# A change to a kernel

A Trainium2 kernel in raw Bass. Each change is traced through the code before it is run; then its result is given, and at the end why.

## The kernel

This version passes the check below. Parts that the changes do not touch are left out, as marked.

~~~python
from contextlib import ExitStack
import concourse.bass as bass
from concourse import mybir
F32 = mybir.dt.float32
F32R = mybir.dt.float32r
I32 = mybir.dt.int32
ALU = mybir.AluOpType
ACT = mybir.ActivationFunctionType
AX = mybir.AxisListType
P = 128
EPS = 1e-5
SBUF_START = 16512
def perceiver_layer(nc, x, ctx, WQ, WK, WV, WO, bO, q_w, q_b, k_w, k_b, v_w, v_b, l_w, l_b,
                    w_gate, w_up, w_down, out):
    NB, SQ, D = x.shape
    SL = ctx.shape[1]
    HD = WQ.shape[1]
    KD = D // P
    NT = HD // P
    DH = P // 2
    TOK = NB * SQ
    NI = TOK // P
    G = NB * NT
    JF = SL // P
    JR = SL - JF * P
    NJ = JF + 1
    NC = 4
    CW = (SL - 1) // NC
    SLP = NC * CW + 2
    HID = w_gate.shape[0]
    NM = HID // P
    SCALE = float(DH) ** -0.5
    assert NC * CW + 1 == SL and CW % 2 == 0 and SQ == DH and 0 < JR < P and NT == 8
    GROUPS = [(0, 4), (4, 8), (8, 12), (12, NJ)]
    CTG = [(0, 2), (2, 4), (4, 6), (6, 8), (8, 10), (10, 11), (11, 12), (12, NJ)]
    NG, NCT = len(GROUPS), len(CTG)
    RING = NT * NG + NCT
    CT_STEP = NT - 2
    place = [SBUF_START]
    def sb(name, shape, dt=F32, at=None):
        n = 4
        for s in shape[1:]:
            n *= s
        n = (n + 31) // 32 * 32
        if at is None:
            at = place[0]
            place[0] += n
        return nc.alloc_sbuf_tensor_at(name, shape, dt, offset=at)
    ident = sb("ident", [P, P])
    xs = sb("xs", [P, NI, D])
    bo_row = sb("bo_row", [P, D])
    lb_row = sb("lb_row", [P, D])
    vb_row = sb("vb_row", [P, HD])
    qb_col = sb("qb_col", [P, NT])
    kb_col = sb("kb_col", [P, NT])
    stats = sb("stats", [P, NI, 6])
    meanvar = sb("meanvar", [P, NI, 2])
    veps = sb("veps", [P, NI])
    std = sb("std", [P, NI])
    rstd = sb("rstd", [P, NI])
    rowmax = sb("rowmax", [P, 2])
    negmax = sb("negmax", [P, 2])
    expsum = sb("expsum", [P, 2])
    rowsum = sb("rowsum", [P, 2])
    rinv = sb("rinv", [P, 2])
    warm = sb("warm", [P, 8])
    colmax = sb("colmax", [P, 2, 2 * NT])
    colsum = sb("colsum", [P, 2, 2 * NT])
    colinv = sb("colinv", [P, 2, 2 * NT])
    xn = sb("xn", [P, NI, D])
    xnT = sb("xnT", [P, KD, TOK])
    heads_at = place[0]
    headsT = sb("headsT", [P, NT, TOK])
    WQs = sb("WQs", [P, KD, HD], at=heads_at)
    WKs = sb("WKs", [P, KD, HD], at=heads_at + 4 * KD * HD)
    WVs = sb("WVs", [P, KD, HD])
    wo_at = place[0]
    WKT = sb("WKT", [P, NT, D])
    WOs = sb("WOs", [P, NT, D], at=wo_at)
    qbd_at = place[0]
    qbd = sb("qbd", [P, NT, NB, P])
    work_at = place[0]
    ctxT = sb("ctxT", [P, 2, KD, SLP], F32R)
    probs = sb("probs", [P, SL])
    probsT = sb("probsT", [P, 2, NJ, P], F32R)
    qp = sb("qp", [P, 2, KD, P], F32R)
    o_lo = sb("o_lo", [P, D])
    o_sb = sb("o_sb", [P, D])
    oT = sb("oT", [P, KD, P])
    raw_at = place[0]
    raw = sb("raw", [P, NJ, D])
    ctxs_at = place[0]
    ctxs = sb("ctxs", [P, 2, NJ, 2, D], F32R)
    assert place[0] <= nc.sbuf_usable_end, place[0]
    nat = [sb(f"nat{n}", [P, NT, D] if n < 3 else [P, KD, HD], at=raw_at + n * 4 * HD * KD) for n in range(4)]
    assert raw_at + 4 * 4 * HD * KD <= ctxs_at + 4 * NJ * 2 * D
    wT = [sb(f"wT{n}", [P, KD, HD] if n < 3 else [P, NT, D], at=qbd_at + n * 4 * HD * KD) for n in range(4)]
    FB = 4 * NM * D
# ... lines 99 to 102 left out
    kT2 = sb("kT2", [P, NT, TOK], at=work_at + 4 * NT * NB * P)
    assert work_at + 4 * NT * (NB * P + TOK) <= raw_at
    s1_at = ctxs_at + 4 * NJ * 2 * D
    v2 = sb("v2", [P, NI, HD], at=s1_at)
    att = sb("att", [P, 2, 2 * NT, SQ], at=s1_at + 4 * NI * HD)
    assert s1_at + 4 * (NI * HD + 4 * NT * SQ) <= place[0]
    hT = sb("hT", [P, NM, TOK], at=qbd_at)
    gs = sb("gs", [P, 2, TOK], at=qbd_at + 4 * NM * TOK)
# ... lines 111 to 113 left out
    def row(v, n):
        return v.rearrange("(a n) -> a n", a=1).broadcast_to([P, n])
    with ExitStack() as es:
        ps = es.enter_context(nc.psum_tensor("ps", [P, 8, 512], F32))
        SC, TP, ACC, MISC = 0, 4, 6, 7
        QB = [SC, SC + 1, SC + 2, SC + 3, SC, SC + 1, ACC, TP + 1]
        XT = [TP, TP, SC]
        def sem(name):
            return es.enter_context(nc.semaphore(name))
        x_loaded, wq_loaded, wk_loaded, wv_loaded = [sem(f"x_loaded{i}") for i in range(NI)], sem("wq_loaded"), sem("wk_loaded"), sem("wv_loaded")
# ... lines 124 to 127 left out
        ln_stats, ln_mv, ln_veps, ln_std, ln_rstd, ln_done = (
            sem("ln_stats"), sem("ln_mv"), sem("ln_veps"), sem("ln_std"), sem("ln_rstd"), sem("ln_done"))
# ... lines 130 to 132 left out
        ring_filled, ring_hi, ring_freed = sem("ring_filled"), sem("ring_hi"), sem("ring_freed")
        scores_filled, row_max, neg_max, exp_done, sum_done, rinv_ready = (
            sem("scores_filled"), sem("row_max"), sem("neg_max"), sem("exp_done"), sem("sum_done"), sem("rinv_ready"))
# ... lines 136 to 148 left out
        CORD = (1, 2, 3, 0)
        block = es.enter_context(nc.Block())
        def ct_base(b):
            return 0 if isinstance(b, int) and b == 0 else b * RING - NG
        def t_base(b, t, last):
            return NCT + b * RING + t * NG + (NCT if t > CT_STEP and not last else 0)
        def ring_bank(n):
            return TP + n % 2
        def wt_dest(n):
            if n < 16:
                w, c = wT[n // 4], n % 4
            else:
                w, c = fT[(n - 16) // 3], (n - 16) % 3
            return w[:].rearrange("p a b -> p (a b)")[:, c * 512:(c + 1) * 512]
        def wt_bank(n):
            return n % 8 if n < 16 else 4 + n % 4
        def batches(eng, step):
            for t in range(NT):
                step(0, t, True, False)
            with eng.Fori(1, NB - 1) as b:
                for t in range(NT):
                    step(b, t, False, False)
            for t in range(NT):
                step(NB - 1, t, False, True)
        @block.sync
        def _(sp):
            def load_raw(b):
                sp.dma_start(raw[:, 0:JF, :], ctx[b, 0:JF * P, :].rearrange("(p j) d -> p j d", j=JF)
                             ).then_inc(raw_loaded, 16)
                sp.dma_start(raw[0:JR, JF, :], ctx[b, JF * P:SL, :]).then_inc(raw_loaded, 16)
            for i in range(NI):
                sp.dma_start(xs[:, i, :], x_tok[:, i, :]).then_inc(x_loaded[i], 16)
            sp.dma_start(WQs[:], WQ.rearrange("(k p) n -> p k n", p=P)).then_inc(wq_loaded, 16)
            load_raw(0)
            sp.dma_start(WVs[:], WV.rearrange("(k p) n -> p k n", p=P)).then_inc(wv_loaded, 16)
            sp.wait_ge(ring_filled, NCT)
            sp.wait_ge(ctx_ready, 1)
            load_raw(1)
            with sp.Fori(2, NB) as b:
                sp.wait_ge(ring_filled, ct_base(b - 1) + NCT)
                sp.wait_ge(ctx_ready, b)
                load_raw(b)
            sp.wait_ge(ring_filled, ct_base(NB - 1) + NCT)
            sp.wait_ge(ctx_ready, NB)
            sp.wait_ge(av_filled, NT * (NB - 1))
# ... lines 194 to 202 left out
            for i in range(NI):
                sp.wait_ge(x_ready, 2 * NI + i + 1)
                sp.dma_start(out_tok[:, i, :], xs[:, i, :]).then_inc(stored, 16)
            sp.wait_ge(stored, 16 * NI)
        @block.gpsimd
        def _(pool):
            pool.memset(ident[:], 0.0).then_inc(ident_zeroed, 1)
            pool.wait_ge(ident_zeroed, 1)
            pool.affine_select(out=ident[:], in_=ident[:], compare_op=ALU.not_equal, fill=1.0, base=0,
                               pattern=[[-1, P]], channel_multiplier=1).then_inc(ident_ready, 1)
            pool.memset(ctxT[:, :, :, SL:SLP].bitcast(F32), 0.0).then_inc(pads_zeroed, 1)
            for half in range(2):
                lo, hi = half * DH, half * DH + DH
# ... lines 216 to 254 left out
            for n in range(3):
                pool.tensor_scalar(fnat[n], fint[n][:], 1.0 / 127.0, None, ALU.mult).then_inc(f_scaled, 1)
        @block.scalar
        def _(act):
# ... lines 259 to 265 left out
            def table(func, n):
                act.wait_ge(ident_ready, 1)
                act.activation(warm[:, n:n + 1], ident[:, 0:1], func)
            def ln_sqrt(n, i):
                act.wait_ge(ln_veps, NI * n + i + 1)
                act.activation(std[:, i:i + 1], veps[:, i:i + 1], ACT.Sqrt).then_inc(ln_std, 1)
            def xnT_copy(n):
                act.wait_ge(xnT_filled, 2 * n + 1)
                act.activation(xnT[:, 0, :], ps[:, XT[n], :], ACT.Copy).then_inc(xnT_lo_copied, 1)
# ... lines 275 to 277 left out
            for c in range(4):
                act.wait_ge(wkT_filled, c + 1)
                act.activation(WKT[:, 2 * c:2 * c + 2, :].rearrange("p t d -> p (t d)"), ps[:, SC + c, :], ACT.Copy
                               ).then_inc(wkT_copied, 1)
            xnT_copy(0)
            def q_copy(t):
                act.wait_ge(q_filled, t + 1)
                act.activation(qbd[0:DH, t, :, 0:DH], ps[0:DH, QB[t], :].rearrange("p (b q) -> p b q", q=SQ),
                               ACT.Copy).then_inc(q_low, 1)
            def ct_hi(b, i):
                j0, j1 = CTG[i]
                w = (j1 - j0) * P if j1 < NJ else JR
                act.wait_ge(ring_filled, ct_base(b) + i + 1)
                src = ps[:, ring_bank(i), :].rearrange("p (k n) -> p k n", k=KD)[:, :, 0:w]
                act.activation(ctxT[:, 0, :, j0 * P:j0 * P + w], src, ACT.Copy).then_inc(ring_hi, 1)
            def t_hi(b, t, i, last):
                j0, j1 = GROUPS[i]
                rows = P if j1 < NJ else JR
                act.wait_ge(ring_filled, t_base(b, t, last) + i + 1)
                act.activation(probsT[0:rows, 0, j0:j1, :].rearrange("p j n -> p (j n)"),
                               ps[0:rows, ring_bank(i), 0:(j1 - j0) * P], ACT.Copy).then_inc(ring_hi, 1)
            def qp_split_hi(g):
                act.wait_ge(qp_filled, g + 1)
                act.activation(qp[:, 0, :, :].rearrange("p k n -> p (k n)"), ps[:, MISC, 0:D], ACT.Copy
                               ).then_inc(qp_hi, 1)
            def exps(g, par):
                act.wait_ge(neg_max, g + 1)
                act.activation(probs[:, 0:NC * CW].rearrange("p (c n) -> p c n", c=NC), ps[:, SC:SC + NC, 0:CW],
                               ACT.Exp, bias=negmax[:, par:par + 1], scale=SCALE, accum_out=expsum[:, par:par + 1])
                act.activation(probs[:, SL - 1:SL], ps[:, SC + NC - 1, CW:CW + 1], ACT.Exp,
                               bias=negmax[:, par:par + 1], scale=SCALE).then_inc(exp_done, 1)
            def o_scale_lo(g, par):
                act.wait_ge(av_filled, g + 1)
                act.wait_ge(rinv_ready, g + 1)
                act.wait_ge(o_ready, g)
                act.activation(o_lo[:], ps[:, ACC, D:2 * D], ACT.Copy, scale=rinv[:, par:par + 1]
                               ).then_inc(olo_ready, 1)
            def ot_copy(g):
                act.wait_ge(ot_filled, g + 1)
                act.activation(oT[:].rearrange("p k n -> p (k n)"), ps[:, MISC, 0:D], ACT.Copy).then_inc(ot_copied, 1)
            def heads_low(b, t, g):
                act.wait_ge(vp_filled, g + 1)
                act.activation(headsT[0:DH, t, bass.ds(b * SQ, SQ)], ps[0:DH, MISC, 0:DH], ACT.Copy).then_inc(vp_low, 1)
            act.wait_ge(qbd_zeroed, 2)
            q_copy(0)
            for i in range(NCT):
                if i % 2 == 0:
                    q_copy(i // 2 + 1)
                ct_hi(0, i)
            qp_split_hi(0)
            q_copy(5)
            table(ACT.Exp, 1)
            qp_split_hi(1)
            exps(0, 0)
            for t in range(6, NT):
                q_copy(t)
            def step(b, t, first, last):
                g = b * NT + t
                before = not (first and t == 0)
                pb, pt = (b, t - 1) if t else (b - 1, NT - 1)
                if before:
                    o_scale_lo(g - 1, (t + 1) % 2)
                t_hi(b, t, 0, last)
                t_hi(b, t, 1, last)
                if before:
                    ot_copy(g - 1)
                t_hi(b, t, 2, last)
                t_hi(b, t, 3, last)
                if before:
                    heads_low(pb, pt, g - 1)
                ct = t == CT_STEP and not last
                if not (last and t >= NT - 2):
                    qp_split_hi(g + 2)
                for i in range(2 if ct else 0):
                    ct_hi(b + 1, i)
                if not (last and t == NT - 1):
                    exps(g + 1, (t + 1) % 2)
                for i in range(2, NCT if ct else 0):
                    ct_hi(b + 1, i)
            batches(act, step)
            o_scale_lo(G - 1, (NT - 1) % 2)
            ot_copy(G - 1)
            heads_low(NB - 1, NT - 1, G - 1)
            def wt_copy(n, dst):
                act.wait_ge(wt_filled, n + 1)
                act.activation(dst, ps[:, wt_bank(n), :], ACT.Copy).then_inc(wt_act, 1)
            table(ACT.Sqrt, 2)
            for n in range(0, 16, 2):
                wt_copy(n, wt_dest(n))
            for i in range(NI):
                ln_sqrt(1, i)
            xnT_copy(1)
            table(ACT.Exp, 3)
            act.wait_ge(q2_zeroed, 2)
            for t in range(NT):
                act.wait_ge(p_filled, t + 1)
                act.activation(q2[0:DH, t, :, 0:DH], ps[0:DH, t % 4, :].rearrange("p (b q) -> p b q", q=SQ),
                               ACT.Identity, bias=qb_col[0:DH, t:t + 1]).then_inc(p_act, 1)
            for t in range(NT):
                act.wait_ge(p_filled, NT + t + 1)
                act.activation(kT2[:, t, :], ps[:, t % 4, :], ACT.Identity, bias=kb_col[:, t:t + 1]
                               ).then_inc(p_act, 1)
            def heads2_low(i):
                for n, c in enumerate(CORD):
                    act.wait_ge(c_filled, 4 * i + n + 1)
                    b = 2 * i + c // 2
                    t0 = (c % 2) * 4
                    act.activation(headsT[0:DH, t0:t0 + 4, b * SQ:(b + 1) * SQ],
                                   ps[0:DH, 4 + c, :].rearrange("p (t n) -> p t n", n=P)[:, :, 0:DH],
                                   ACT.Copy).then_inc(c_low, 1)
            def soft_exp(i):
                act.wait_ge(s_shifted, i + 1)
                act.activation(att[:, i % 2, :, :], att[:, i % 2, :, :], ACT.Exp, scale=SCALE).then_inc(s_exp, 1)
            for n in range(16, 18):
                wt_copy(n, wt_dest(n))
# ... lines 393 to 417 left out
        def _(dve):
            def layer_norm(n, i, loads, value):
                m = NI * n + i + 1
                dve.wait_ge(loads, value)
                dve.bn_stats(stats[:, i, :], xs[:, i, :]).then_inc(ln_stats, 1)
                dve.wait_ge(ln_stats, m)
                dve.bn_aggr(meanvar[:, i, :], stats[:, i, :]).then_inc(ln_mv, 1)
                dve.wait_ge(ln_mv, m)
                dve.tensor_scalar(veps[:, i:i + 1], meanvar[:, i, 1:2], EPS, None, ALU.add).then_inc(ln_veps, 1)
                dve.wait_ge(ln_std, m)
                dve.reciprocal(rstd[:, i:i + 1], std[:, i:i + 1]).then_inc(ln_rstd, 1)
                dve.wait_ge(ln_rstd, m)
                dve.tensor_scalar(xn[:, i, :], xs[:, i, :], meanvar[:, i, 0:1], rstd[:, i:i + 1],
                                  ALU.subtract, ALU.mult).then_inc(ln_done, 1)
            def xnT_copy(n):
                dve.wait_ge(xnT_filled, 2 * n + 2)
                dve.tensor_copy(xnT[:, 1, :], ps[:, XT[n] + 1, :]).then_inc(xnT_hi_copied, 1)
            for i in range(NI):
                layer_norm(0, i, x_loaded[i], 16)
            xnT_copy(0)
            def q_copy(t):
                dve.wait_ge(q_filled, t + 1)
                dve.tensor_copy(qbd[DH:P, t, :, DH:P], ps[DH:P, QB[t], :].rearrange("p (b q) -> p b q", q=SQ)
                                ).then_inc(q_high, 1)
            def ct_lo(b, i):
                j0, j1 = CTG[i]
                w = (j1 - j0) * P if j1 < NJ else JR
                dve.wait_ge(ring_hi, ct_base(b) + i + 1)
                src = ps[:, ring_bank(i), :].rearrange("p (k n) -> p k n", k=KD)[:, :, 0:w]
                dve.tensor_tensor(ctxT[:, 1, :, j0 * P:j0 * P + w], src,
                                  ctxT[:, 0, :, j0 * P:j0 * P + w].bitcast(F32), ALU.subtract).then_inc(ring_freed, 1)
            def t_lo(b, t, i, last):
                j0, j1 = GROUPS[i]
                rows = P if j1 < NJ else JR
                dve.wait_ge(ring_hi, t_base(b, t, last) + i + 1)
                dve.tensor_tensor(probsT[0:rows, 1, j0:j1, :].rearrange("p j n -> p (j n)"),
                                  ps[0:rows, ring_bank(i), 0:(j1 - j0) * P],
                                  probsT[0:rows, 0, j0:j1, :].rearrange("p j n -> p (j n)").bitcast(F32),
                                  ALU.subtract).then_inc(ring_freed, 1)
            def qp_split_lo(g):
                dve.wait_ge(qp_hi, g + 1)
                dve.tensor_tensor(qp[:, 1, :, :].rearrange("p k n -> p (k n)"), ps[:, MISC, 0:D],
                                  qp[:, 0, :, :].rearrange("p k n -> p (k n)").bitcast(F32), ALU.subtract
                                  ).then_inc(qp_ready, 1)
            def maxima(g, par):
                dve.wait_ge(scores_filled, g + 1)
                dve.tensor_reduce(rowmax[:, par:par + 1], ps[:, SC:SC + NC, 0:CW], AX.XY, ALU.max).then_inc(row_max, 1)
                dve.wait_ge(row_max, g + 1)
                dve.tensor_scalar(negmax[:, par:par + 1], rowmax[:, par:par + 1], ps[:, SC + NC - 1, CW:CW + 1],
                                  -SCALE, ALU.max, ALU.mult).then_inc(neg_max, 1)
            def sums(g, par):
                dve.wait_ge(exp_done, g + 1)
                dve.tensor_tensor(rowsum[:, par:par + 1], expsum[:, par:par + 1], probs[:, SL - 1:SL], ALU.add
                                  ).then_inc(sum_done, 1)
                dve.wait_ge(sum_done, g + 1)
                dve.reciprocal(rinv[:, par:par + 1], rowsum[:, par:par + 1]).then_inc(rinv_ready, 1)
            def o_finish(g, par):
                dve.wait_ge(rinv_ready, g + 1)
                dve.wait_ge(olo_ready, g + 1)
                dve.scalar_tensor_tensor(out=o_sb[:], in0=ps[:, ACC, 0:D], scalar=rinv[:, par:par + 1], in1=o_lo[:],
                                         op0=ALU.mult, op1=ALU.add).then_inc(o_ready, 1)
            def heads_high(b, t, g):
                dve.wait_ge(vp_filled, g + 1)
                dve.tensor_copy(headsT[DH:P, t, bass.ds(b * SQ, SQ)], ps[DH:P, MISC, DH:P]).then_inc(vp_high, 1)
            dve.wait_ge(qbd_zeroed, 2)
            q_copy(0)
            for i in range(NCT):
                if i % 2 == 0:
                    q_copy(i // 2 + 1)
                ct_lo(0, i)
            qp_split_lo(0)
            q_copy(5)
            maxima(0, 0)
            qp_split_lo(1)
            for t in range(6, NT):
                q_copy(t)
            sums(0, 0)
            def step(b, t, first, last):
                g = b * NT + t
                before = not (first and t == 0)
                pb, pt = (b, t - 1) if t else (b - 1, NT - 1)
                if before:
                    o_finish(g - 1, (t + 1) % 2)
                for i in range(NG):
                    t_lo(b, t, i, last)
                if before:
                    heads_high(pb, pt, g - 1)
                ct = t == CT_STEP and not last
                if not (last and t == NT - 1):
                    maxima(g + 1, (t + 1) % 2)
                if not (last and t >= NT - 2):
                    qp_split_lo(g + 2)
                for i in range(2 if ct else 0):
                    ct_lo(b + 1, i)
                if not (last and t == NT - 1):
                    sums(g + 1, (t + 1) % 2)
                for i in range(2, NCT if ct else 0):
                    ct_lo(b + 1, i)
            batches(dve, step)
            o_finish(G - 1, (NT - 1) % 2)
            heads_high(NB - 1, NT - 1, G - 1)
            def wt_copy(n, dst):
                dve.wait_ge(wt_filled, n + 1)
                dve.tensor_copy(dst, ps[:, wt_bank(n), :]).then_inc(wt_dve, 1)
            def add_bias(n, bias):
                dve.wait_ge(rows_loaded, 16 * 5)
                for i in range(NI):
                    dve.tensor_tensor(xs[:, i, :], xs[:, i, :], bias[:], ALU.add).then_inc(xb_ready, 1)
                dve.wait_ge(xb_ready, NI * (n + 1))
            def add_y(n, i, bank):
                dve.wait_ge(y_filled, NI * n + i + 1)
                dve.tensor_tensor(xs[:, i, :], ps[:, bank, 0:D], xs[:, i, :], ALU.add).then_inc(x_ready, 1)
            for n in range(1, 16, 2):
                wt_copy(n, wt_dest(n))
            add_bias(0, bo_row)
            for i in range(NI):
                add_y(0, i, i)
                layer_norm(1, i, x_ready, i + 1)
            xnT_copy(1)
            dve.wait_ge(q2_zeroed, 2)
            for t in range(NT):
                dve.wait_ge(p_filled, t + 1)
                dve.tensor_scalar(q2[DH:P, t, :, DH:P], ps[DH:P, t % 4, :].rearrange("p (b q) -> p b q", q=SQ),
                                  qb_col[DH:P, t:t + 1], None, ALU.add).then_inc(p_dve, 1)
            for n in range(2 * NI):
                i, c = n // 2, n % 2
                dve.wait_ge(p_filled, 2 * NT + n + 1)
                dve.tensor_tensor(v2[:, i, c * 512:(c + 1) * 512], ps[:, 4 + n % 4, :],
                                  vb_row[:, c * 512:(c + 1) * 512], ALU.add).then_inc(p_dve, 1)
            add_bias(1, lb_row)
            def soft_shift(i):
                bank = 2 * (i % 2)
                sc = ps[:, bank:bank + 2, :].rearrange("p c (h q) -> p (c h) q", q=SQ)
                dve.wait_ge(s_filled, i + 1)
                dve.tensor_reduce(colmax[:, i % 2, :], sc, AX.X, ALU.max).then_inc(col_max, 1)
                dve.wait_ge(col_max, i + 1)
                if i >= 2:
                    dve.wait_ge(c_filled, 4 * (i - 1))
                dve.tensor_tensor(att[:, i % 2, :, :], sc, colmax[:, i % 2, :].unsqueeze(2).broadcast_to([P, 2 * NT, SQ]),
                                  ALU.subtract).then_inc(s_shifted, 1)
            def soft_norm(i):
                dve.wait_ge(s_exp, i + 1)
                dve.tensor_reduce(colsum[:, i % 2, :], att[:, i % 2, :, :], AX.X, ALU.add).then_inc(col_sum, 1)
                dve.wait_ge(col_sum, i + 1)
                dve.reciprocal(colinv[:, i % 2, :], colsum[:, i % 2, :]).then_inc(col_inv, 1)
                dve.wait_ge(col_inv, i + 1)
                dve.tensor_tensor(att[:, i % 2, :, :], att[:, i % 2, :, :],
                                  colinv[:, i % 2, :].unsqueeze(2).broadcast_to([P, 2 * NT, SQ]), ALU.mult).then_inc(att_ready, 1)
            def heads2_high(i):
                for n, c in enumerate(CORD):
                    dve.wait_ge(c_filled, 4 * i + n + 1)
                    b = 2 * i + c // 2
                    t0 = (c % 2) * 4
                    dve.tensor_copy(headsT[DH:P, t0:t0 + 4, b * SQ:(b + 1) * SQ],
                                    ps[DH:P, 4 + c, :].rearrange("p (t n) -> p t n", n=P)[:, :, DH:P]
                                    ).then_inc(c_high, 1)
# ... lines 574 to 600 left out
        def _(pe):
            def transpose_xn(n, i):
                pe.wait_ge(ln_done, NI * n + i + 1)
                for k in range(KD):
                    ins = pe.transpose(ps[:, XT[n] + k, i * P:(i + 1) * P], xn[:, i, k * P:(k + 1) * P], ident[:])
                    if i == NI - 1:
                        ins.then_inc(xnT_filled, 1)
            pe.wait_ge(ident_ready, 1)
            pe.wait_ge(wk_loaded, 16)
            for t in range(NT):
                for k in range(KD):
                    c = (t % 2) * D + k * P
                    ins = pe.transpose(ps[:, SC + t // 2, c:c + P], WKs[:, k, t * P:(t + 1) * P], ident[:])
                if t % 2:
                    ins.then_inc(wkT_filled, 1)
# ... lines 616 to 620 left out
            def project_q(t):
                if t < 4:
                    pe.wait_ge(wkT_copied, t + 1)
                elif t < 6:
                    pe.wait_ge(q_low, t - 3)
                    pe.wait_ge(q_high, t - 3)
                for k in range(KD):
                    ins = pe.matmul(ps[:, QB[t], :], WQs[:, k, t * P:(t + 1) * P], xnT[:, k, :],
                                    start=(k == 0), stop=(k == KD - 1))
                ins.then_inc(q_filled, 1)
            def ctx_transposes(b, i):
                j0, j1 = CTG[i]
                n = ct_base(b) + i
                if not (isinstance(b, int) and b == 0 and i < 2):
                    pe.wait_ge(ring_freed, n - 1)
                for k in range(KD):
                    for j in range(j0, j1):
                        r = P if j < JF else JR
                        c = k * 2 * P + (j - j0) * P
                        ins = pe.transpose(ps[:, ring_bank(i), c:c + r], raw[0:r, j, k * P:(k + 1) * P],
                                           ident[0:r, 0:r])
                ins.then_inc(ring_filled, 1)
            def probs_transposes(b, t, i, last):
                j0, j1 = GROUPS[i]
                pe.wait_ge(ring_freed, t_base(b, t, last) + i - 1)
                for j in range(j0, j1):
                    r = P if j < JF else JR
                    c = (j - j0) * P
                    ins = pe.transpose(ps[0:r, ring_bank(i), c:c + P], probs[:, j * P:j * P + r], ident[:])
                ins.then_inc(ring_filled, 1)
            def q_by_wk(b, t, g):
                for k in range(KD):
                    ins = pe.matmul(ps[:, MISC, k * P:(k + 1) * P], WKT[:, t, k * P:(k + 1) * P], qbd[:, t, b, :],
                                    start=True, stop=True)
                ins.then_inc(qp_filled, 1)
            def scores_part(part):
                order = [(k, a, c) for k in range(KD) for a, c in ((0, 0), (0, 1), (1, 0))]
                runs = [(r, n) for r in range(len(order)) for n in range(NC)]
                for r, n in runs[6 * part:6 * part + 6]:
                    k, a, c = order[r]
                    w = CW if n < NC - 1 else CW + 2
                    ins = pe.matmul(ps[:, SC + n, 0:w], qp[:, a, k, :], ctxT[:, c, k, n * CW:n * CW + w],
                                    start=(r == 0), stop=(r == len(order) - 1))
                if part == 3:
                    ins.then_inc(scores_filled, 1)
            def o_transposes(g):
                pe.wait_ge(o_ready, g + 1)
                for k in range(KD):
                    ins = pe.transpose(ps[:, MISC, k * P:(k + 1) * P], o_sb[:, k * P:(k + 1) * P], ident[:])
                ins.then_inc(ot_filled, 1)
            def by_wv(t, g):
                pe.wait_ge(ot_copied, g + 1)
                for k in range(KD):
                    ins = pe.matmul(ps[:, MISC, 0:P], WVs[:, k, t * P:(t + 1) * P], oT[:, k, :],
                                    start=(k == 0), stop=(k == KD - 1))
                ins.then_inc(vp_filled, 1)
            project_q(0)
            for i in range(NCT):
                if i % 2 == 0:
                    project_q(i // 2 + 1)
                    pe.wait_ge(raw_loaded, 32)
                ctx_transposes(0, i)
            pe.wait_ge(q_low, 1)
            pe.wait_ge(q_high, 1)
            q_by_wk(0, 0, 0)
            project_q(5)
            pe.wait_ge(q_low, 6)
            pe.wait_ge(q_high, 6)
            pe.wait_ge(pads_zeroed, 1)
            pe.wait_ge(ring_freed, NCT)
            pe.wait_ge(qp_ready, 1)
            for part in range(4):
                scores_part(part)
            q_by_wk(0, 1, 1)
            for t in range(6, NT):
                project_q(t)
            pe.wait_ge(q_low, NT)
            pe.wait_ge(q_high, NT)
            pe.wait_ge(wv_loaded, 16)
            def step(b, t, first, last):
                g = b * NT + t
                before = not (first and t == 0)
                after = not (last and t == NT - 1)
                ct = t == CT_STEP and not last
                pt = t - 1 if t else NT - 1
                pe.wait_ge(exp_done, g + 1)
                if after:
                    pe.wait_ge(qp_ready, g + 2)
                    if t == NT - 1:
                        pe.wait_ge(ring_freed, ct_base(b + 1) + NCT)
                for i in range(NG):
                    probs_transposes(b, t, i, last)
                    if i == 2 and before:
                        pe.wait_ge(qp_ready, g + 2 if after else g + 1)
                        o_transposes(g - 1)
                    if after:
                        scores_part(i)
                if before:
                    by_wv(pt, g - 1)
                if before:
                    pe.wait_ge(o_ready, g)
                pe.wait_ge(ctx_ready, b + 1)
                cti = 0
                for j in range(NJ):
                    if ct and (j < 2 or j >= 7):
                        if j == 0:
                            pe.wait_ge(raw_loaded, 32 * b + 64)
                        ctx_transposes(b + 1, cti)
                        cti += 1
                    r = P if j < JF else JR
                    for i, (j0, j1) in enumerate(GROUPS):
                        if j == j0:
                            pe.wait_ge(ring_freed, t_base(b, t, last) + i + 1)
                    pe.matmul(ps[:, ACC, :], probsT[0:r, 0, j, :],
                              ctxs[0:r, b % 2, j, :, :].rearrange("p a d -> p (a d)"), start=(j == 0), stop=False)
                    ins = pe.matmul(ps[:, ACC, 0:D], probsT[0:r, 1, j, :], ctxs[0:r, b % 2, j, 0, :],
                                    start=False, stop=(j == NJ - 1))
                    if j == 2 and not (last and t >= NT - 2):
                        nb, nt = (b, t + 2) if t < NT - 2 else (b + 1, t + 2 - NT)
                        if before:
                            pe.wait_ge(vp_low, g)
                            pe.wait_ge(vp_high, g)
                        else:
                            pe.wait_ge(qp_ready, g + 2)
                        q_by_wk(nb, nt, g + 2)
                ins.then_inc(av_filled, 1)
                assert cti == (NCT if ct else 0)
            batches(pe, step)
            pe.wait_ge(vp_low, G - 1)
            pe.wait_ge(vp_high, G - 1)
            o_transposes(G - 1)
            by_wv(NT - 1, G - 1)
            def weight_transposes(n, pieces):
                if 8 <= n < 16:
                    s = wt_dve if n % 2 else wt_act
                    pe.wait_ge(s, (n - 8) // 2 + 1)
                elif n >= 20:
                    pe.wait_ge(wt_act, 8 + n - 19)
                for c, piece in enumerate(pieces):
                    ins = pe.transpose(ps[:, wt_bank(n), c * P:(c + 1) * P], piece, ident[:])
                ins.then_inc(wt_filled, 1)
            pe.wait_ge(vp_low, G)
# ... lines 763 to 771 left out
            def project(src, w, i, bank):
                for t in range(NT):
                    ins = pe.matmul(ps[:, bank, 0:D], src[:, t, i * P:(i + 1) * P], w[:, t, :],
                                    start=(t == 0), stop=(t == NT - 1))
                ins.then_inc(y_filled, 1)
# ... lines 777 to 806 left out
            def self_scores(i):
                if i >= 2:
                    pe.wait_ge(s_shifted, i - 1)
                for t in range(NT):
                    bank = 2 * (i % 2) + t // 4
                    for e in range(2):
                        lo = e * SQ
                        ins = pe.matmul(ps[lo:lo + SQ, bank, (t % 4) * P:(t % 4 + 1) * P],
                                        kT2[:, t, i * P + lo:i * P + lo + SQ], q2[:, t, 2 * i + e, :],
                                        start=True, stop=True)
                ins.then_inc(s_filled, 1)
# ... lines 818 to 853 left out
            def gate_up(m):
                if m >= 2:
                    pe.wait_ge(h_ready, m - 1)
                for u in range(2):
                    for k in range(KD):
                        ins = pe.matmul(ps[:, 2 * (m % 2) + u, :], fT[u][:, k, m * P:(m + 1) * P], xnT[:, k, :],
                                        start=(k == 0), stop=(k == KD - 1))
                    ins.then_inc(g_filled, 1)
            def down(m):
                pe.wait_ge(h_ready, m + 1)
                for i in range(NI):
                    ins = pe.matmul(ps[:, 4 + i, 0:D], hT[:, m, i * P:(i + 1) * P], fT[2][:, m, :],
                                    start=(m == 0), stop=(m == NM - 1))
                    if m == NM - 1:
                        ins.then_inc(y_filled, 1)
# ... lines 869 to 873 left out
_INS = ['x', 'ctx_1024', 'L0_xattn_WQ', 'L0_xattn_WK', 'L0_xattn_WV', 'L0_xattn_WO', 'L0_xattn_bO',
        'L0_attn_q_w', 'L0_attn_q_b', 'L0_attn_k_w', 'L0_attn_k_b', 'L0_attn_v_w', 'L0_attn_v_b',
        'L0_attn_l_w', 'L0_attn_l_b', 'L0_ffn_w_gate', 'L0_ffn_w_up', 'L0_ffn_w_down']
_OUTS = [((8, 64, 256), 'float32')]
def kernel(**inputs):
# ... lines 879 to 884 left out
    for name in _INS:
        a = _np.ascontiguousarray(inputs[name])
        arrays[f"in_{name}_dram"] = a
        args.append(nc.dram_tensor(f"in_{name}_dram", a.shape, _mybir.dt.from_np(a.dtype), kind="ExternalInput").ap())
    for i, (shape, dtype) in enumerate(_OUTS):
        dt = _mybir.dt.from_np(_np.dtype(dtype))
        args.append(nc.dram_tensor(f"out_{i}_dram", shape, dt, kind="ExternalOutput").ap())
# ... lines 892 to 895 left out
~~~

## The check

Each version is built for the chip and then run in the instruction-level simulator with its race detector on. The run must end, and the outputs must be finite and agree with the reference within bounds. A version can fail by a data race, a semaphore race, a deadlock, NaN or inf, wrong values, a read of memory that it has not written, or a refusal by the build. The simulator fills memory that was never written with NaN and refuses most reads of bytes that still belong to an earlier tile.

## Change 1, to the kernel above

~~~diff
--- before.py
+++ after.py
@@ -26,6 +26,7 @@
     NJ = JF + 1
     NC = 4
     CW = (SL - 1) // NC
+    CL = (NC - 1) * CW
     SLP = NC * CW + 2
     HID = w_gate.shape[0]
     NM = HID // P
@@ -36,6 +37,10 @@
     NG, NCT = len(GROUPS), len(CTG)
     RING = NT * NG + NCT
     CT_STEP = NT - 2
+    CT_AT = (0, 1, 4, 7, 10)
+    CT_EARLY = len(CT_AT)
+    CT_NEED = [next(i for i, c in enumerate(CTG) if c[1] * P >= min((n + 1) * CW + 2 * (n == NC - 1), JF * P + 1)) + 1
+               for n in range(NC)]
     place = [SBUF_START]
     def sb(name, shape, dt=F32, at=None):
         n = 4
@@ -58,9 +63,9 @@
     veps = sb("veps", [P, NI])
     std = sb("std", [P, NI])
     rstd = sb("rstd", [P, NI])
-    rowmax = sb("rowmax", [P, 2])
+    rowmax = sb("rowmax", [P, 2, 2])
     negmax = sb("negmax", [P, 2])
-    expsum = sb("expsum", [P, 2])
+    expsum = sb("expsum", [P, 2, 2])
     rowsum = sb("rowsum", [P, 2])
     rinv = sb("rinv", [P, 2])
     warm = sb("warm", [P, 8])
@@ -81,7 +86,7 @@
     qbd = sb("qbd", [P, NT, NB, P])
     work_at = place[0]
     ctxT = sb("ctxT", [P, 2, KD, SLP], F32R)
-    probs = sb("probs", [P, SL])
+    probs = sb("probs", [P, 2, SL])
     probsT = sb("probsT", [P, 2, NJ, P], F32R)
     qp = sb("qp", [P, 2, KD, P], F32R)
     o_lo = sb("o_lo", [P, D])
@@ -302,10 +307,10 @@
                                ).then_inc(qp_hi, 1)
             def exps(g, par):
                 act.wait_ge(neg_max, g + 1)
-                act.activation(probs[:, 0:NC * CW].rearrange("p (c n) -> p c n", c=NC), ps[:, SC:SC + NC, 0:CW],
-                               ACT.Exp, bias=negmax[:, par:par + 1], scale=SCALE, accum_out=expsum[:, par:par + 1])
-                act.activation(probs[:, SL - 1:SL], ps[:, SC + NC - 1, CW:CW + 1], ACT.Exp,
-                               bias=negmax[:, par:par + 1], scale=SCALE).then_inc(exp_done, 1)
+                act.activation(probs[:, par, 0:CL].rearrange("p (c n) -> p c n", c=NC - 1), ps[:, SC:SC + NC - 1, 0:CW],
+                               ACT.Exp, bias=negmax[:, par:par + 1], scale=SCALE, accum_out=expsum[:, par, 0:1])
+                act.activation(probs[:, par, CL:SL], ps[:, SC + NC - 1, 0:SL - CL], ACT.Exp, bias=negmax[:, par:par + 1],
+                               scale=SCALE, accum_out=expsum[:, par, 1:2]).then_inc(exp_done, 1)
             def o_scale_lo(g, par):
                 act.wait_ge(av_filled, g + 1)
                 act.wait_ge(rinv_ready, g + 1)
@@ -335,25 +340,37 @@
                 g = b * NT + t
                 before = not (first and t == 0)
                 pb, pt = (b, t - 1) if t else (b - 1, NT - 1)
+                ct = t == CT_STEP and not last
+                spread = t == NT - 1 and not last
                 if before:
                     o_scale_lo(g - 1, (t + 1) % 2)
-                t_hi(b, t, 0, last)
-                t_hi(b, t, 1, last)
-                if before:
+                if spread:
+                    for i in range(CT_EARLY, NCT):
+                        ct_hi(b + 1, i)
                     ot_copy(g - 1)
-                t_hi(b, t, 2, last)
-                t_hi(b, t, 3, last)
+                    t_hi(b, t, 0, last)
+                    t_hi(b, t, 1, last)
+                else:
+                    t_hi(b, t, 0, last)
+                    t_hi(b, t, 1, last)
+                    if before:
+                        ot_copy(g - 1)
+                    t_hi(b, t, 2, last)
+                    t_hi(b, t, 3, last)
                 if before:
                     heads_low(pb, pt, g - 1)
-                ct = t == CT_STEP and not last
+                if spread:
+                    t_hi(b, t, 2, last)
                 if not (last and t >= NT - 2):
                     qp_split_hi(g + 2)
                 for i in range(2 if ct else 0):
                     ct_hi(b + 1, i)
                 if not (last and t == NT - 1):
                     exps(g + 1, (t + 1) % 2)
-                for i in range(2, NCT if ct else 0):
+                for i in range(2, CT_EARLY if ct else 0):
                     ct_hi(b + 1, i)
+                if spread:
+                    t_hi(b, t, 3, last)
             batches(act, step)
             o_scale_lo(G - 1, (NT - 1) % 2)
             ot_copy(G - 1)
@@ -433,7 +450,21 @@
                 dve.wait_ge(xnT_filled, 2 * n + 2)
                 dve.tensor_copy(xnT[:, 1, :], ps[:, XT[n] + 1, :]).then_inc(xnT_hi_copied, 1)
             for i in range(NI):
-                layer_norm(0, i, x_loaded[i], 16)
+                dve.wait_ge(x_loaded[i], 16)
+                dve.bn_stats(stats[:, i, :], xs[:, i, :]).then_inc(ln_stats, 1)
+            for i in range(NI):
+                dve.wait_ge(ln_stats, i + 1)
+                dve.bn_aggr(meanvar[:, i, :], stats[:, i, :]).then_inc(ln_mv, 1)
+            for i in range(NI):
+                dve.wait_ge(ln_mv, i + 1)
+                dve.tensor_scalar(veps[:, i:i + 1], meanvar[:, i, 1:2], EPS, None, ALU.add).then_inc(ln_veps, 1)
+            for i in range(NI):
+                dve.wait_ge(ln_std, i + 1)
+                dve.reciprocal(rstd[:, i:i + 1], std[:, i:i + 1]).then_inc(ln_rstd, 1)
+            for i in range(NI):
+                dve.wait_ge(ln_rstd, i + 1)
+                dve.tensor_scalar(xn[:, i, :], xs[:, i, :], meanvar[:, i, 0:1], rstd[:, i:i + 1],
+                                  ALU.subtract, ALU.mult).then_inc(ln_done, 1)
             xnT_copy(0)
             def q_copy(t):
                 dve.wait_ge(q_filled, t + 1)
@@ -459,15 +490,18 @@
                 dve.tensor_tensor(qp[:, 1, :, :].rearrange("p k n -> p (k n)"), ps[:, MISC, 0:D],
                                   qp[:, 0, :, :].rearrange("p k n -> p (k n)").bitcast(F32), ALU.subtract
                                   ).then_inc(qp_ready, 1)
-            def maxima(g, par):
-                dve.wait_ge(scores_filled, g + 1)
-                dve.tensor_reduce(rowmax[:, par:par + 1], ps[:, SC:SC + NC, 0:CW], AX.XY, ALU.max).then_inc(row_max, 1)
+            def max_first(g, par):
+                dve.wait_ge(scores_filled, 2 * g + 1)
+                dve.tensor_reduce(rowmax[:, par, 0:1], ps[:, SC:SC + NC - 1, 0:CW], AX.XY, ALU.max)
+            def max_last(g, par):
+                dve.wait_ge(scores_filled, 2 * g + 2)
+                dve.tensor_reduce(rowmax[:, par, 1:2], ps[:, SC + NC - 1, 0:SL - CL], AX.X, ALU.max).then_inc(row_max, 1)
                 dve.wait_ge(row_max, g + 1)
-                dve.tensor_scalar(negmax[:, par:par + 1], rowmax[:, par:par + 1], ps[:, SC + NC - 1, CW:CW + 1],
+                dve.tensor_scalar(negmax[:, par:par + 1], rowmax[:, par, 0:1], rowmax[:, par, 1:2],
                                   -SCALE, ALU.max, ALU.mult).then_inc(neg_max, 1)
             def sums(g, par):
                 dve.wait_ge(exp_done, g + 1)
-                dve.tensor_tensor(rowsum[:, par:par + 1], expsum[:, par:par + 1], probs[:, SL - 1:SL], ALU.add
+                dve.tensor_tensor(rowsum[:, par:par + 1], expsum[:, par, 0:1], expsum[:, par, 1:2], ALU.add
                                   ).then_inc(sum_done, 1)
                 dve.wait_ge(sum_done, g + 1)
                 dve.reciprocal(rinv[:, par:par + 1], rowsum[:, par:par + 1]).then_inc(rinv_ready, 1)
@@ -487,7 +521,8 @@
                 ct_lo(0, i)
             qp_split_lo(0)
             q_copy(5)
-            maxima(0, 0)
+            max_first(0, 0)
+            max_last(0, 0)
             qp_split_lo(1)
             for t in range(6, NT):
                 q_copy(t)
@@ -498,21 +533,39 @@
                 pb, pt = (b, t - 1) if t else (b - 1, NT - 1)
                 if before:
                     o_finish(g - 1, (t + 1) % 2)
-                for i in range(NG):
-                    t_lo(b, t, i, last)
-                if before:
+                ct = t == CT_STEP and not last
+                spread = t == NT - 1 and not last
+                more = not (last and t == NT - 1)
+                par = (t + 1) % 2
+                if spread:
+                    for i in range(CT_EARLY, NCT):
+                        ct_lo(b + 1, i)
+                    max_first(g + 1, par)
+                    t_lo(b, t, 0, last)
+                    max_last(g + 1, par)
+                    t_lo(b, t, 1, last)
                     heads_high(pb, pt, g - 1)
-                ct = t == CT_STEP and not last
-                if not (last and t == NT - 1):
-                    maxima(g + 1, (t + 1) % 2)
+                    t_lo(b, t, 2, last)
+                else:
+                    for i in range(3):
+                        t_lo(b, t, i, last)
+                    if more:
+                        max_first(g + 1, par)
+                    t_lo(b, t, 3, last)
+                    if before:
+                        heads_high(pb, pt, g - 1)
+                    if more:
+                        max_last(g + 1, par)
                 if not (last and t >= NT - 2):
                     qp_split_lo(g + 2)
                 for i in range(2 if ct else 0):
                     ct_lo(b + 1, i)
-                if not (last and t == NT - 1):
-                    sums(g + 1, (t + 1) % 2)
-                for i in range(2, NCT if ct else 0):
+                if more:
+                    sums(g + 1, par)
+                for i in range(2, CT_EARLY if ct else 0):
                     ct_lo(b + 1, i)
+                if spread:
+                    t_lo(b, t, 3, last)
             batches(dve, step)
             o_finish(G - 1, (NT - 1) % 2)
             heads_high(NB - 1, NT - 1, G - 1)
@@ -646,22 +699,20 @@
                 for j in range(j0, j1):
                     r = P if j < JF else JR
                     c = (j - j0) * P
-                    ins = pe.transpose(ps[0:r, ring_bank(i), c:c + P], probs[:, j * P:j * P + r], ident[:])
+                    ins = pe.transpose(ps[0:r, ring_bank(i), c:c + P], probs[:, t % 2, j * P:j * P + r], ident[:])
                 ins.then_inc(ring_filled, 1)
             def q_by_wk(b, t, g):
                 for k in range(KD):
                     ins = pe.matmul(ps[:, MISC, k * P:(k + 1) * P], WKT[:, t, k * P:(k + 1) * P], qbd[:, t, b, :],
                                     start=True, stop=True)
                 ins.then_inc(qp_filled, 1)
-            def scores_part(part):
+            def scores_chunk(n):
                 order = [(k, a, c) for k in range(KD) for a, c in ((0, 0), (0, 1), (1, 0))]
-                runs = [(r, n) for r in range(len(order)) for n in range(NC)]
-                for r, n in runs[6 * part:6 * part + 6]:
-                    k, a, c = order[r]
-                    w = CW if n < NC - 1 else CW + 2
+                w = CW if n < NC - 1 else CW + 2
+                for r, (k, a, c) in enumerate(order):
                     ins = pe.matmul(ps[:, SC + n, 0:w], qp[:, a, k, :], ctxT[:, c, k, n * CW:n * CW + w],
                                     start=(r == 0), stop=(r == len(order) - 1))
-                if part == 3:
+                if n >= NC - 2:
                     ins.then_inc(scores_filled, 1)
             def o_transposes(g):
                 pe.wait_ge(o_ready, g + 1)
@@ -689,8 +740,8 @@
             pe.wait_ge(pads_zeroed, 1)
             pe.wait_ge(ring_freed, NCT)
             pe.wait_ge(qp_ready, 1)
-            for part in range(4):
-                scores_part(part)
+            for n in range(NC):
+                scores_chunk(n)
             q_by_wk(0, 1, 1)
             for t in range(6, NT):
                 project_q(t)
@@ -703,30 +754,40 @@
                 after = not (last and t == NT - 1)
                 ct = t == CT_STEP and not last
                 pt = t - 1 if t else NT - 1
+                spread = t == NT - 1 and not last
                 pe.wait_ge(exp_done, g + 1)
                 if after:
                     pe.wait_ge(qp_ready, g + 2)
-                    if t == NT - 1:
-                        pe.wait_ge(ring_freed, ct_base(b + 1) + NCT)
-                for i in range(NG):
-                    probs_transposes(b, t, i, last)
-                    if i == 2 and before:
+                for n in range(NC):
+                    if spread:
+                        pe.wait_ge(ring_freed, ct_base(b + 1) + CT_NEED[n])
+                    if not spread:
+                        probs_transposes(b, t, n, last)
+                    elif n == NC - 1:
+                        probs_transposes(b, t, 0, last)
+                    if n == 2 and before and not spread:
                         pe.wait_ge(qp_ready, g + 2 if after else g + 1)
                         o_transposes(g - 1)
                     if after:
-                        scores_part(i)
+                        scores_chunk(n)
+                    if spread and n < NC - 1:
+                        ctx_transposes(b + 1, CT_EARLY + n)
+                    if spread and n == NC - 2:
+                        o_transposes(g - 1)
+                if spread:
+                    probs_transposes(b, t, 1, last)
                 if before:
                     by_wv(pt, g - 1)
                 if before:
                     pe.wait_ge(o_ready, g)
                 pe.wait_ge(ctx_ready, b + 1)
-                cti = 0
                 for j in range(NJ):
-                    if ct and (j < 2 or j >= 7):
+                    if ct and j in CT_AT:
                         if j == 0:
                             pe.wait_ge(raw_loaded, 32 * b + 64)
-                        ctx_transposes(b + 1, cti)
-                        cti += 1
+                        ctx_transposes(b + 1, CT_AT.index(j))
+                    if spread and j in (1, 5):
+                        probs_transposes(b, t, 2 + j // 5, last)
                     r = P if j < JF else JR
                     for i, (j0, j1) in enumerate(GROUPS):
                         if j == j0:
@@ -744,7 +805,6 @@
                             pe.wait_ge(qp_ready, g + 2)
                         q_by_wk(nb, nt, g + 2)
                 ins.then_inc(av_filled, 1)
-                assert cti == (NCT if ct else 0)
             batches(pe, step)
             pe.wait_ge(vp_low, G - 1)
             pe.wait_ge(vp_high, G - 1)
~~~

### Trace

1. The hunks, in order.
   - Constants: adds `CL`, `CT_AT`, `CT_EARLY`=5 and `CT_NEED`.
   - SBUF: `rowmax` and `expsum` become [P,2,2]; `probs` becomes [P,2,SL].
   - ACT `exps`: two activations, over banks 0-2 and bank 3, each with its own `accum_out`.
   - ACT `step`: `spread` case (t=7, not last) takes `ct_hi` 5-7 first and moves `t_hi` 2 and 3.
   - DVE first layer norm: stage by stage over i.
   - DVE `maxima` splits into `max_first`/`max_last`; `scores_filled` is counted twice per g; `sums` adds two accumulators.
   - DVE `step`: matching reorder.
   - PE: transposes read `probs[:, t % 2]`; `scores_chunk(n)` does one bank at a time; three context transposes move into step 7.

2. Shapes. `x` is (8,64,256): NB=8, TOK=512, NI=4, D=256, KD=2, HD=1024. SL is not printed as a number. The groups force NJ=13, and `SL=4*CW+1` with CW even puts SL between 1537 and 1657. A trial value is 1601: CW=400, JR=65, CL=1200. CTG ends at columns 256, 512, 768, 1024, 1280, 1408, 1536, 1664. `CT_NEED` asks for columns 400, 800, 1200 and min(1602,1537), giving 2, 4, 5, 8. `next` always finds an entry, since 1537 ≤ 1664.

3. Space, at SL=1601. Start 16512; `ident` through `kb_col` bring 27328; `stats` through `warm` 27744; the three column buffers 28128; `xn`, `xnT` 36320; `headsT` 52704; `WVs` 60896; `WKT` 69088; `qbd` 101856; `ctxT` (25632) 127488; `probs` (12808 padded to 12832) 140320; `probsT` 153632; `qp` 155680; the three o buffers 158752; `raw` 172064; `ctxs` 225312. The Trainium skill gives 224 KiB = 229376 bytes active, with a 16 KiB scratch that fits a start of 16512. About 4064 bytes remain, if `nc.sbuf_usable_end` is that end. The largest SL adds 56*24 = 1344 bytes, which still fits.

4. Overlays. `kT2` ends at work_at+49152 = 151008, and raw_at is 158752, so its assert holds. `nat` ends at ctxs_at+19456, inside `ctxs` half 0, while batch 7 uses half 1. `v2`/`att` need 24576 of half 1's 26624. The larger `probs` moves later buffers by 6400 bytes. The placements at lines 99-102 and 111-113 are left out, so they are not guessed.

5. Ring numbering. RING=40. For b=0, step 6 fills are 32-35, context fills for b=1 are 36-43, and `t_base(0,7,False)`=8+28+8=44. PE issues contexts 0-4 in step 6 and 5, 6, 7 after chunks 0, 1, 2 of step 7; only then does `probs_transposes(b, t, 0, last)` follow. ACT and DVE take 5-7 first as well, then 0-3. The order agrees on all three engines. Step 0 of the next batch starts at 48, and the two banks alternate without a break. Middle trip b=3: contexts 156-163, probabilities 164-167, next batch 168. Last batch: `spread` and `ct` are false and t=7 starts at 8+280+28=316, one after step 6's fills 312-315.

6. Can step 6 block itself? Context 2 at j=4 waits ring_freed 37, which needs `ct_lo(1,0)` behind `qp_split_lo(g + 2)`. Its `q_by_wk` is issued at j=2, before j=4. Context 3 at j=7 waits 38. Context 4 at j=10 waits 39, behind `sums(g+1)`; those scores were already issued. No cycle.

7. Step 7, b=0, g=7.
   - PE passes exp_done 8, qp_ready 9 and ring_freed 38; chunk 0, context 5 (wait 40); chunk 1 (40), context 6 (41); chunk 2 (41), context 7 (42).
   - ACT's `o_scale_lo(6)` needs av_filled 7, finished in step 6, then `ct_hi` 5-7. DVE's `o_finish(6)` precedes `ct_lo` 5-7, so `o_transposes(6)` gets o_ready 7.
   - PE's n=3 wait for 44 needs `ct_lo` 7 only, ahead of `max_first` on DVE.
   - Probabilities 0, chunk 3 and probabilities 1 (wait 44) issue; `by_wv` gets `ot_copy` ahead of `t_hi` 0.
   - At j=1 probabilities 2 wait 45, met by `t_lo` 0, since `max_first` has chunk 2. At j=2, vp_low/vp_high 7 come after `t_hi`/`t_lo` 1. At j=5 probabilities 3 wait 46. At j=8 47 is `t_lo` 2.
   - At j=12 the wait is 48. `t_lo` 3 stands behind `qp_split_lo(9)` and `sums(8)`; the former was fed at j=2, the latter by chunk 3. No cycle appears.

8. Does chunk n read `ctxT` while contexts 5-7 are written? Those write columns 1280 and up. Chunks 0-2 end at 3*CW, at most 1242. Chunk 3 waits for all eight, and the pad was zeroed under `pads_zeroed`. The old batch's last scores were issued in step 6 before context 0, and `ct_hi` follows `ring_filled`. The suspicion closes on `pe.wait_ge(ring_freed, ct_base(b + 1) + CT_NEED[n])`.

9. `probs`. `exps(g+1)` writes parity (t+1)%2 while PE may still transpose parity t%2 in step 7 (probabilities 2 and 3). The two parities are separate bytes. The write overtakes at worst step g-1's transposes, which precede chunk 3 of g+1 on PE; the Trainium skill states that matmuls complete in program order, and a transpose is one. The chain runs through scores_filled, neg_max and ACT. NT is even, so g and t share parity across batches. Columns 0:CL and CL:SL cover all that is transposed.

10. PSUM. `max_first` reads banks 0-2 while PE may write bank 3 or a ring bank: different banks. `exps` follows neg_max, thus both reductions. PE's next writes to banks 0-3 follow exp_done. In `spread`, `o_transposes` writes MISC after qp_ready g+2, awaited at the top of the step. `by_wv` follows ot_copied, and `q_by_wk` follows both vp waits. ACC restarts after o_ready g.

11. Semaphore counts. Chunks 2 and 3 each increment `scores_filled`, so g=0 gives 1 and 2, g=7 gives 15 and 16. The waits `2 * g + 1` and `2 * g + 2` match; one engine increments. `max_first` has no increment; is its result visible to the `tensor_scalar`? `max_last`'s reduction follows it, and the wait on `row_max` follows that. The Trainium skill calls the VectorE queue strict FIFO and holds a read-after-write safe with a semaphore or one intervening op. Both are present. `expsum[:, par, 0:1]` is followed by a second activation that carries exp_done, on another strict FIFO queue.

12. Reuse of small buffers. `exps(g+1)` rewrites `expsum[par]` after neg_max g+2, which DVE reaches after `sums(g-1)`. `rinv[par]` is rewritten after `o_finish(g-1)`, which waited for `olo_ready`. `negmax[par]` is rewritten after `sums(g-1)` saw exp_done. All close.

13. Values and operands. The maximum covers 3*CW plus CW+1 columns, all SL. The sum is of two disjoint accumulators. `tensor_scalar` takes one pointer scalar and one immediate, both inputs in SBUF at partition 0. Each chunk starts with r=0 and stops at r=5 in its own bank, so the new loop order keeps accumulation.

14. Layer norm. Each stage waits the i+1 count of the stage before; totals stay 4 each, so the second norm's m=5..8 matches. `ln_sqrt` waits only ln_veps; its first loop is left out, but all four increments precede DVE's first ln_std wait, so DVE cannot starve it. `meanvar` was awaited through ln_mv before use.

15. Forecast: a pass. The riskiest new access is chunk 0-2's read of `ctxT` beside contexts 5-7, closed by the `CT_NEED` wait and columns 1242 < 1280. Remaining doubt is the narrow SBUF margin and the left-out overlays.

Verdict before the run: it passes the check (chance of passing: 86 in 100).

### Result

The version passed the check.

## Why change 1 passed

A near version failed with a data race:

~~~text
RaceCondition: Single-core race (core 0)
WRITE(probs_80) without proper synchronization with prior op READ(probs_80) which is PE instruction #652, but this WRITE is only synchronized with PE instructions through #647.
Prior Instruction I-3216 :  PE Matmult wait:S[ring_freed]>=46 out=[dt.float32@ps_set+2560:[[4096, 65], [1, 128]]] in=[dt.float32@ident_49_set:[[128, 128], [1, 128]], dt.float32@probs_80_set+1536:[[1601, 128], [1, 65]]] start_tensor_calc=True stop_tensor_calc=True is_transpose=True tile_size=(128, 128) tile_position=(0, 0)  update:S[ring_filled]++1
[cut]
~~~

From that version to this one:

~~~diff
--- before.py
+++ after.py
@@ -87,5 +87,5 @@
     work_at = place[0]
     ctxT = sb("ctxT", [P, 2, KD, SLP], F32R)
-    probs = sb("probs", [P, SL])
+    probs = sb("probs", [P, 2, SL])
     probsT = sb("probsT", [P, 2, NJ, P], F32R)
     qp = sb("qp", [P, 2, KD, P], F32R)
@@ -308,7 +308,7 @@
             def exps(g, par):
                 act.wait_ge(neg_max, g + 1)
-                act.activation(probs[:, 0:CL].rearrange("p (c n) -> p c n", c=NC - 1), ps[:, SC:SC + NC - 1, 0:CW],
+                act.activation(probs[:, par, 0:CL].rearrange("p (c n) -> p c n", c=NC - 1), ps[:, SC:SC + NC - 1, 0:CW],
                                ACT.Exp, bias=negmax[:, par:par + 1], scale=SCALE, accum_out=expsum[:, par, 0:1])
-                act.activation(probs[:, CL:SL], ps[:, SC + NC - 1, 0:SL - CL], ACT.Exp, bias=negmax[:, par:par + 1],
+                act.activation(probs[:, par, CL:SL], ps[:, SC + NC - 1, 0:SL - CL], ACT.Exp, bias=negmax[:, par:par + 1],
                                scale=SCALE, accum_out=expsum[:, par, 1:2]).then_inc(exp_done, 1)
             def o_scale_lo(g, par):
@@ -700,5 +700,5 @@
                     r = P if j < JF else JR
                     c = (j - j0) * P
-                    ins = pe.transpose(ps[0:r, ring_bank(i), c:c + P], probs[:, j * P:j * P + r], ident[:])
+                    ins = pe.transpose(ps[0:r, ring_bank(i), c:c + P], probs[:, t % 2, j * P:j * P + r], ident[:])
                 ins.then_inc(ring_filled, 1)
             def q_by_wk(b, t, g):
~~~

The weakest place is `probs`. In the `spread` step, PE issues `probs_transposes(b, t, 2 + j // 5, last)` at j=1 and j=5, after `scores_chunk(3)`. That chunk's `scores_filled` lets DVE form `negmax`, and `exps(g+1)` itself waits only `neg_max`. On ACT it stands behind `t_hi(b, t, 2, last)`, which waits for transposes 2, but ahead of `t_hi(b, t, 3, last)`. So the exponentials of the next group may start while group g's transpose 3 is still reading.

The near version shows it. Its message names a PE transpose that waits `S[ring_freed]>=46` and reads `probs_80_set+1536` with 65 columns: group 3 of step 7 in batch 0, where `t_base` is 44 and 44+3-1=46. The write is ordered only through PE #647, the read is #652. The writing instruction is cut from the message; it is likely `exps(8, 0)`, the second activation, whose range `CL:SL` covers column 1536.

Here `exps` writes `probs[:, par, ...]` with par=(t+1)%2 and the transposes read `probs[:, t % 2, ...]`, so the bytes differ. The half that group g's transposes read is next written by `exps(g+2)`, one step later, after that step's `scores_chunk(3)`, which PE issues after these transposes. Before the change, all four `probs_transposes` preceded `scores_part(3)`, so one buffer sufficed. The rule, that a write must be ordered after earlier reads of the same bytes, comes from the message.

On a chip. No chip run of this version is shown, and a pass in the simulator leaves that open.

The trace in hindsight. The forecast was right. Step 9 decided it: probabilities 3 may still read while `exps(g+1)` writes, and the parities are separate bytes, with reuse closed by chunk 3 of the next group. Step 9 is wrong to name probabilities 2 as well: in the `spread` step ACT passes `t_hi(b, t, 2, last)`, which waits for their `ring_filled`, before `exps(g+1)`. Step 15 ranks the `ctxT` read as riskiest, a judgement the near version's message does not bear out, since `probs` was what failed there. The count in step 7, probabilities 3 waiting 46, is the wait in the message, and SL=1601 in step 2 matches its row length. Step 3's space doubt is settled for the build by the pass. Steps 4 and 14 leave lines 99-102, 111-113 and the first `ln_sqrt` loop unseen; the pass settles them for the simulator only.

To carry over. When reads of a buffer are moved behind the instruction whose semaphore releases the next write to it, check that the buffer has a second half and that both the writer's and reader's parity follow the same group count.
